# A change to a kernel

A Trainium2 kernel in Tile for eight cores. Each change is traced through the code before it is run; then its result is given, and at the end why.

## The inputs

From the reference program:

~~~python
kernel_name = 'mk_prb_d1_jaxref_r4_0041d0'
~~~

The reference program's inputs, by name, type and shape, before any split over the cores:

~~~text
L0_attn_x: bfloat16 [4, 2048, 256]
L0_attn_w_q: bfloat16 [256, 256]
L0_attn_w_k: bfloat16 [256, 256]
L0_attn_w_v: bfloat16 [256, 256]
L0_attn_w_o: bfloat16 [256, 256]
L0_ffn_weight: bfloat16 [256, 256]
L0_ffn_bias: bfloat16 [256]
L0_ffn_delta_w: bfloat16 [256, 8]
L0_ffn_delta_act: bfloat16 [1]
~~~

## The kernel

This version passes the check below.

~~~python
import math
import concourse.bass as bass
import concourse.tile as tile
from concourse import mybir
F32 = mybir.dt.float32
BF16 = mybir.dt.bfloat16
I16 = mybir.dt.int16
I32 = mybir.dt.int32
ALU = mybir.AluOpType
ACTF = mybir.ActivationFunctionType
AX = mybir.AxisListType
N_CORES = 8
HEADS, HD, D = 16, 16, 256
OWN = 1024
NKT = 16
NPAIR = 8
LN2 = math.log(2.0)
QSCALE = 0.25 * 128.0 / LN2
EXP_SCALE = LN2 / 128.0
MARGIN = 70.0
SHIFTS = (0, 43, 85)
def dve_unit(n):
    return False
def input_shard_spec():
    return {"L0_attn_x": (("core_a", "core_b"), None, None)}
def kernel(tc, ins, outs):
    nc = tc.nc
    out = outs[0]
    xf = ins["L0_attn_x"][:, :, :].flatten_outer_dims()
    pid = nc.sync.partition_id()
    cst = tc.alloc_tile_pool(name="cst", bufs=1)
    wrk = tc.alloc_tile_pool(name="wrk", bufs=3)
    pp = tc.alloc_tile_pool(name="pp", bufs=6)
    ps_s = tc.alloc_tile_pool(name="ps_s", bufs=3, space=bass.MemoryType.PSUM)
    ps_o = tc.alloc_tile_pool(name="ps_o", bufs=2, space=bass.MemoryType.PSUM)
    pools = [ps_o, ps_s, pp, wrk, cst]
    def misc_ps(shape, dtype=F32):
        return ps_o.tile(shape, dtype, tag="o", name="misc")
    x_sb = cst.tile([128, 16, D], BF16, name="x_sb")
    own0 = nc.sync.snap((pid % 2) * OWN)
    oth0 = nc.sync.snap(OWN - (pid % 2) * OWN)
    for g in range(4):
        base = own0 if g < 2 else oth0
        rows = xf[bass.ds(base + (g % 2) * 512, 512), :]
        nc.sync.dma_start(
            out=x_sb[:, g * 4 : g * 4 + 4, :],
            in_=rows.rearrange("(t p) d -> p t d", p=128),
        )
    wraw = {}
    for nm in ("w_k", "w_q", "w_v", "w_o"):
        t = cst.tile([128, 2, D], BF16, name=nm)
        nc.scalar.dma_start(out=t[:], in_=ins["L0_attn_" + nm][:, :].rearrange("(c p) i -> p c i", p=128))
        wraw[nm] = t
    wf_raw = cst.tile([128, 2, D], BF16, name="wf_raw")
    nc.gpsimd.dma_start(out=wf_raw[:], in_=ins["L0_ffn_weight"][:, :].rearrange("(c p) i -> p c i", p=128))
    dw = cst.tile([128, 2, 8], BF16, name="dw")
    nc.gpsimd.dma_start(out=dw[:], in_=ins["L0_ffn_delta_w"][:, :].rearrange("(c p) i -> p c i", p=128))
    bias_sb = cst.tile([1, D], BF16, name="bias_sb")
    nc.gpsimd.dma_start(out=bias_sb[:], in_=ins["L0_ffn_bias"][:].rearrange("(a i) -> a i", a=1))
    da = cst.tile([128, 1], BF16, name="da")
    nc.gpsimd.dma_start(out=da[:], in_=ins["L0_ffn_delta_act"][:].rearrange("(a i) -> a i", a=1).to_broadcast([128, 1]))
    ones_f = cst.tile([128, 128], F32, name="ones_f")
    nc.gpsimd.memset(ones_f[:], 1.0)
    id_f = cst.tile([128, 128], F32, name="id_f")
    nc.gpsimd.affine_select(out=id_f[:], in_=ones_f[:], compare_op=ALU.is_equal, fill=0.0, base=0,
                            pattern=[[-1, 128]], channel_multiplier=1)
    ident = cst.tile([128, 128], BF16, name="ident")
    nc.vector.tensor_copy(ident[:], id_f[:])
    eps_t = cst.tile([128, 1], F32, name="eps_t")
    nc.gpsimd.memset(eps_t[:], 1e-5)
    tiny_t = cst.tile([128, 1], F32, name="tiny_t")
    nc.gpsimd.memset(tiny_t[:], 1e-18)
    ones512 = cst.tile([128, 512], BF16, name="ones512")
    nc.gpsimd.memset(ones512[:], 1.0)
    e_k = cst.tile([128, 64], BF16, name="e_k")
    nc.gpsimd.memset(e_k[:], 0.0)
    nc.gpsimd.memset(e_k[0:1, 16:17], 1.0)
    nc.gpsimd.memset(e_k[0:1, 48:49], 1.0)
    sel = cst.tile([128, 2, 17], BF16, name="sel")
    for j in range(2):
        nc.vector.tensor_add(sel[:, j, :], ident[:, 32 * j : 32 * j + 17], ident[:, 64 + 32 * j : 64 + 32 * j + 17])
    v_sb = cst.tile([128, NKT, HEADS, 32], BF16, name="v_sb")
    nc.gpsimd.memset(v_sb[:], 1.0)
    wqt = cst.tile([128, 2, HEADS, 32], BF16, name="wqt")
    wkt = cst.tile([128, 2, HEADS, 32], BF16, name="wkt")
    nc.gpsimd.memset(wqt[:], 0.0)
    nc.gpsimd.memset(wkt[:], 0.0)
    cpl = cst.tile([128, 8, HEADS, 32], BF16, name="cpl")
    nc.gpsimd.memset(cpl[:], 0.0)
    xn_bf = cst.tile([128, 16, D], BF16, name="xn_bf")
    mv = cst.tile([128, 16, 2], F32, name="mv")
    rstd = cst.tile([128, 16], F32, name="rstd")
    nbias = cst.tile([128, 16], F32, name="nbias")
    xt = cst.tile([128, 2, 2048], BF16, name="xt")
    def layernorm(g):
        for t in range(4 * g, 4 * g + 4):
            st = wrk.tile([128, 6], F32, tag="bn", name="st")
            nc.vector.bn_stats(st[:], x_sb[:, t, :])
            nc.vector.bn_aggr(mv[:, t, :], st[:])
        sl = slice(4 * g, 4 * g + 4)
        lnv = wrk.tile([128, 4], F32, tag="lnv", name="lnv")
        nc.scalar.activation(lnv[:], mv[:, sl, 1], ACTF.Ln, bias=eps_t[:])
        nc.scalar.activation(rstd[:, sl], lnv[:], ACTF.Exp, scale=-0.5)
        nc.vector.scalar_tensor_tensor(nbias[:, sl], mv[:, sl, 0], -1.0, rstd[:, sl], op0=ALU.mult, op1=ALU.mult)
        for t in range(4 * g, 4 * g + 4):
            nc.vector.tensor_scalar(xn_bf[:, t, :], x_sb[:, t, :], rstd[:, t : t + 1], nbias[:, t : t + 1],
                                    op0=ALU.mult, op1=ALU.add)
        for fc in range(2):
            tp = misc_ps([128, 512], BF16)
            for i in range(4):
                nc.tensor.transpose(tp[:, i * 128 : (i + 1) * 128],
                                    xn_bf[:, 4 * g + i, fc * 128 : (fc + 1) * 128], ident[:])
            nc.vector.tensor_copy(xt[:, fc, g * 512 : (g + 1) * 512], tp[:])
    def transpose_w(src):
        tp = misc_ps([128, 2, D], BF16)
        for fc in range(2):
            for c in range(2):
                nc.tensor.transpose(tp[:, fc, c * 128 : (c + 1) * 128], src[:, c, fc * 128 : (fc + 1) * 128], ident[:])
        return tp
    def pad_heads(dst, tp):
        for fc in range(2):
            nc.vector.tensor_copy(dst[:, fc, :, 0:16], tp[:, fc, :].rearrange("p (h d) -> p h d", h=HEADS))
    pad_heads(wkt, transpose_w(wraw["w_k"]))
    pad_heads(wqt, transpose_w(wraw["w_q"]))
    def simple_t(nm):
        t = cst.tile([128, 2, D], BF16, name=nm + "t")
        nc.vector.tensor_copy(t[:], transpose_w(wraw[nm])[:])
        return t
    wqf = simple_t("w_q")
    wkf = simple_t("w_k")
    wvt = simple_t("w_v")
    for g in range(4):
        layernorm(g)
    k2 = cst.tile([128, HEADS, 16], F32, name="k2")
    q2 = cst.tile([128, 8, HEADS], F32, name="q2")
    def norms2(wt, t, dst):
        ps = misc_ps([128, D])
        for fc in range(2):
            nc.tensor.matmul(ps[:], lhsT=xt[:, fc, t * 128 : (t + 1) * 128], rhs=wt[:, fc, :], start=fc == 0, stop=fc == 1)
        sq = wrk.tile([128, D], F32, tag="sq", name="sq")
        nc.scalar.activation(sq[:], ps[:], ACTF.Square)
        nc.vector.tensor_reduce(dst, sq[:].rearrange("p (h d) -> p h d", h=HEADS), axis=AX.X, op=ALU.add)
    def shifts():
        kmx = cst.tile([128, HEADS], F32, name="kmx")
        nc.vector.tensor_reduce(kmx[:], k2[:], axis=AX.X, op=ALU.max)
        tp = misc_ps([16, 128])
        nc.tensor.transpose(tp[:], kmx[:], id_f[:])
        km1 = cst.tile([16, 1], F32, name="km1")
        nc.vector.tensor_reduce(km1[:], tp[:], axis=AX.X, op=ALU.max)
        kd = cst.tile([16, 16], F32, name="kd")
        nc.vector.tensor_scalar_mul(kd[:], id_f[0:16, 0:16], km1[:])
        kb = misc_ps([128, 16])
        nc.tensor.matmul(kb[:], lhsT=ones_f[0:16, :], rhs=kd[:], start=True, stop=True)
        lnk = cst.tile([128, HEADS], F32, name="lnk")
        nc.scalar.activation(lnk[:], kb[:], ACTF.Ln, bias=tiny_t[:])
        lnq = cst.tile([128, 8, HEADS], F32, name="lnq")
        nc.scalar.activation(lnq[:], q2[:], ACTF.Ln, bias=tiny_t[:])
        nc.vector.tensor_add(lnq[:], lnq[:], lnk[:].unsqueeze(1).to_broadcast([128, 8, HEADS]))
        nc.scalar.activation(lnq[:], lnq[:], ACTF.Exp, scale=0.5)
        nc.vector.tensor_scalar(cpl[:, :, :, 16], lnq[:], -1.0, 4.0 * MARGIN, op0=ALU.mult, op1=ALU.add)
    for t in range(16):
        norms2(wkf, t, k2[:, :, t])
        if t < 8:
            norms2(wqf, t, q2[:, t, :])
    shifts()
    qts, kts = [], []
    for p in range(NPAIR):
        qts.append(cst.tile([128, OWN], BF16, name=f"qt{p}"))
        kts.append(cst.tile([128, OWN], BF16, name=f"kt{p}"))
    xt_kt = xt[:].rearrange("p f (a b t) -> p f a b t", b=2, t=128)
    def proj_k(p, m, eng):
        ps = misc_ps([128, 512])
        for c in range(2):
            o = ps[64 * c : 64 * c + 64, :]
            for fc in range(2):
                nc.tensor.matmul(o, lhsT=wkt[:, fc, 2 * p : 2 * p + 2, :].rearrange("p h d -> p (h d)"),
                                 rhs=xt_kt[:, fc, 4 * m : 4 * m + 4, c, :], start=fc == 0, stop=False)
            nc.tensor.matmul(o, lhsT=e_k[:], rhs=ones512[:], start=False, stop=True)
        dst = kts[p][:, m * 512 : (m + 1) * 512]
        if eng == "act":
            nc.scalar.copy(dst, ps[:])
        else:
            nc.vector.tensor_copy(dst, ps[:])
    def proj_q(p, qb, eng):
        ps = misc_ps([128, 512])
        for c in range(2):
            o = ps[64 * c : 64 * c + 64, :]
            for fc in range(2):
                nc.tensor.matmul(o, lhsT=wqt[:, fc, 2 * p : 2 * p + 2, :].rearrange("p h d -> p (h d)"),
                                 rhs=xt[:, fc, qb * 512 : (qb + 1) * 512], start=fc == 0, stop=fc == 1)
                if fc == 1:
                    continue
                for t in range(4):
                    nc.tensor.matmul(o[:, t * 128 : (t + 1) * 128],
                                     lhsT=cpl[:, qb * 4 + t, 2 * p : 2 * p + 2, :].rearrange("p h d -> p (h d)"),
                                     rhs=ident[:], start=False, stop=False)
        dst = qts[p][:, qb * 512 : (qb + 1) * 512]
        if eng == "act":
            nc.scalar.mul(dst, ps[:], QSCALE)
        else:
            nc.vector.tensor_scalar_mul(dst, ps[:], QSCALE)
    def proj_v(k2, eng):
        ps = misc_ps([128, 2, D])
        for i in range(2):
            kt = 2 * k2 + i
            for fc in range(2):
                nc.tensor.matmul(ps[:, i, :], lhsT=xt[:, fc, kt * 128 : (kt + 1) * 128], rhs=wvt[:, fc, :],
                                 start=fc == 0, stop=fc == 1)
        src = ps[:].rearrange("p k (h d) -> p (k h) d", h=HEADS)
        dst = v_sb[:, 2 * k2 : 2 * k2 + 2, :, 0:16].rearrange("p k h d -> p (k h) d")
        if eng == "act":
            nc.scalar.copy(dst, src)
        else:
            nc.vector.tensor_copy(dst, src)
    proj_k(0, 0, "dve")
    proj_q(0, 0, "act")
    proj_k(0, 1, "act")
    for k in range(8):
        proj_v(k, "act" if k % 2 else "dve")
    wot = simple_t("w_o")
    def fp4_quant(xs, dst_q, n):
        mg = wrk.tile([128, n], I32, tag="mg", name="mg", bufs=2)
        nc.vector.tensor_single_scalar(mg[:], xs.bitcast(I32), 0x7F800000, op=ALU.bitwise_and)
        mgf = wrk.tile([128, n], F32, tag="mgf", name="mgf", bufs=2)
        nc.vector.tensor_scalar(mgf[:], mg[:].bitcast(F32), 1.0, 1.5 * 2.0**22, op0=ALU.max, op1=ALU.mult)
        nc.gpsimd.tensor_add(xs, xs, mgf[:])
        nc.gpsimd.tensor_sub(dst_q, xs, mgf[:])
    def block_scale(src3, nb, scale_out, inv_out, fac):
        am = wrk.tile([128, nb], F32, tag="am", name="am")
        nc.vector.tensor_reduce(am[:], src3, axis=AX.X, op=ALU.max, apply_absolute_value=True)
        nc.vector.tensor_scalar_max(am[:], am[:], 1e-30)
        ei = wrk.tile([128, nb], I32, tag="ei", name="ei")
        nc.vector.tensor_single_scalar(ei[:], am[:].bitcast(I32), 0x7F800000, op=ALU.bitwise_and)
        nc.vector.tensor_scalar_mul(scale_out, ei[:].bitcast(F32), 0.25)
        sf = wrk.tile([128, nb], F32, tag="sf", name="sf")
        if fac is None:
            nc.vector.tensor_copy(sf[:], scale_out)
        elif fac.shape[-1] == 1:
            nc.vector.tensor_scalar_mul(sf[:], scale_out, fac)
        else:
            nc.vector.tensor_mul(sf[:], scale_out, fac)
        nc.vector.reciprocal(inv_out, sf[:])
        return sf
    def exp2_tanh(dst, src, n):
        a = wrk.tile([128, n], F32, tag="et", name="et")
        nc.scalar.activation(a[:], src, ACTF.Exp, scale=8.0)
        nc.vector.tensor_scalar_add(a[:], a[:], 1.0)
        nc.vector.reciprocal(a[:], a[:])
        nc.vector.tensor_scalar(a[:], a[:], -LN2, 0.5 * LN2, op0=ALU.mult, op1=ALU.add)
        nc.scalar.activation(dst, a[:], ACTF.Exp)
    fac_a = cst.tile([128, 1], F32, name="fac_a")
    exp2_tanh(fac_a[:], da[:], 1)
    fac_w = cst.tile([128, 16], F32, name="fac_w")
    exp2_tanh(fac_w[:], dw[:].rearrange("p c b -> p (c b)"), 16)
    wfq = cst.tile([128, 2, D], BF16, name="wfq")
    wft = cst.tile([128, 2, D], BF16, name="wft")
    def ffn_weight():
        n = 2 * D
        w32 = wrk.tile([128, n], F32, tag="xs", name="w32", bufs=2)
        src3 = wf_raw[:].rearrange("p c (b k) -> p (c b) k", k=32)
        sc = wrk.tile([128, 16], F32, tag="sc", name="sc")
        inv = wrk.tile([128, 16], F32, tag="inv", name="inv")
        sf = block_scale(src3, 16, sc[:], inv[:], fac_w[:])
        w3 = w32[:].rearrange("p (b k) -> p b k", k=32)
        nc.vector.tensor_mul(w3, src3, inv[:].unsqueeze(2).to_broadcast([128, 16, 32]))
        nc.gpsimd.tensor_scalar(w32[:], w32[:], 6.0, -6.0, op0=ALU.min, op1=ALU.max)
        q = wrk.tile([128, n], F32, tag="q", name="q", bufs=2)
        fp4_quant(w32[:], q[:], n)
        nc.vector.tensor_scalar_mul(sf[:], sf[:], fac_a[:])
        nc.vector.tensor_mul(wfq[:].rearrange("p c (b k) -> p (c b) k", k=32), q[:].rearrange("p (b k) -> p b k", k=32),
                             sf[:].unsqueeze(2).to_broadcast([128, 16, 32]))
        nc.vector.tensor_copy(wft[:], transpose_w(wfq)[:])
    xq_t = cst.tile([128, 2, OWN], BF16, name="xq_t")
    def ffn_act(t2):
        n = 2 * D
        xs = wrk.tile([128, n], F32, tag="xs", name="xs", bufs=2)
        for i in range(2):
            t = 2 * t2 + i
            nc.gpsimd.tensor_scalar(xs[:, i * D : (i + 1) * D], x_sb[:, t, :], rstd[:, t : t + 1], nbias[:, t : t + 1],
                                    op0=ALU.mult, op1=ALU.add)
        x3 = xs[:].rearrange("p (b k) -> p b k", k=32)
        sc = wrk.tile([128, 16], F32, tag="sc", name="sc")
        inv = wrk.tile([128, 16], F32, tag="inv", name="inv")
        block_scale(x3, 16, sc[:], inv[:], fac_a[:])
        nc.gpsimd.tensor_mul(x3, x3, inv[:].unsqueeze(2).to_broadcast([128, 16, 32]))
        nc.gpsimd.tensor_scalar(xs[:], xs[:], 6.0, -6.0, op0=ALU.min, op1=ALU.max)
        q = wrk.tile([128, n], F32, tag="q", name="q", bufs=2)
        fp4_quant(xs[:], q[:], n)
        xq = wrk.tile([128, n], BF16, tag="xq", name="xq", bufs=2)
        nc.gpsimd.tensor_mul(xq[:].rearrange("p (b k) -> p b k", k=32), q[:].rearrange("p (b k) -> p b k", k=32),
                             sc[:].unsqueeze(2).to_broadcast([128, 16, 32]))
        tp = misc_ps([128, 2, D], BF16)
        for fc in range(2):
            for i in range(2):
                nc.tensor.transpose(tp[:, fc, i * 128 : (i + 1) * 128],
                                    xq[:, i * D + fc * 128 : i * D + (fc + 1) * 128], ident[:])
        nc.vector.tensor_copy(xq_t[:, :, t2 * D : (t2 + 1) * D], tp[:])
    units = [(qb, p, kt) for qb in range(2) for p in range(NPAIR) for kt in range(NKT)]
    s_tiles, p_tiles, o_tiles = {}, {}, {}
    recips = cst.tile([128, 16, 4, 2], F32, name="recips")
    lsum = cst.tile([128, 16, 4, 2], F32, name="lsum")
    attn = [cst.tile([128, 4, D], BF16, name=f"attn{qb}") for qb in range(2)]
    def emit_qk(n):
        qb, p, kt = units[n]
        c, i = kt % 2, kt // 2
        s = ps_s.tile([128, 2, 512], F32, tag="s", name="s")
        s_tiles[n] = s
        for j in range(2):
            r = slice(64 * c + 32 * j, 64 * c + 32 * j + 32)
            nc.tensor.matmul(s[:, j, :], lhsT=kts[p][r, i * 128 : (i + 1) * 128],
                             rhs=qts[p][r, qb * 512 : (qb + 1) * 512], start=True, stop=True)
    def emit_exp(n):
        s = s_tiles.pop(n)
        pt = pp.tile([128, 2, 512], BF16, tag="p", name="pt")
        nc.scalar.activation(pt[:], s[:], ACTF.Exp, scale=EXP_SCALE)
        p_tiles[n] = pt
    def emit_pv(n):
        qb, p, kt = units[n]
        c = kt % 2
        if kt == 0:
            o_tiles[(qb, p)] = ps_o.tile([128, 512], F32, tag="o", name="o_acc")
        o = o_tiles[(qb, p)]
        pt = p_tiles.pop(n)
        for j in range(2):
            r = slice(32 * (2 * c + j), 32 * (2 * c + j) + 32)
            nc.tensor.matmul(o[r, :], lhsT=v_sb[:, kt, 2 * p + j, :], rhs=pt[:, j, :],
                             start=kt < 2, stop=kt >= NKT - 2)
    def emit_norm(qb, p):
        o = o_tiles.pop((qb, p))
        osb = wrk.tile([128, 512], BF16, tag="osb", name="osb", bufs=2)
        nc.vector.tensor_copy(osb[:], o[:])
        nt = misc_ps([128, 4, 2, 17])
        for c in range(4):
            nc.tensor.matmul(nt[:, c, :, :].rearrange("p a b -> p (a b)"), lhsT=osb[:, c * 128 : (c + 1) * 128],
                             rhs=sel[:].rearrange("p a b -> p (a b)"), start=True, stop=True)
        rc = recips[:, qb * 8 + p, :, :]
        ls = lsum[:, qb * 8 + p, :, :]
        nc.vector.tensor_scalar_max(ls, nt[:, :, :, 16], 1e-36)
        nc.vector.reciprocal(rc, ls)
        nc.vector.tensor_mul(
            attn[qb][:, :, 2 * p * HD : (2 * p + 2) * HD].rearrange("p c (a b) -> p c a b", a=2),
            nt[:, :, :, 0:16], rc.unsqueeze(3).to_broadcast([128, 4, 2, 16]))
    every = [cst.tile([128, N_CORES, 4, D], BF16, name=f"every{qb}") for qb in range(2)]
    mine = [cst.tile([128, 4, D], BF16, name=f"mine{qb}") for qb in range(2)]
    out_v = out[:, :, :].flatten_outer_dims().rearrange("(r q c p) d -> q p r c d", r=N_CORES, q=2, c=4, p=128)
    def emit_out(qb):
        for c in range(4):
            tp = misc_ps([128, 2, 128], BF16)
            for fc in range(2):
                nc.tensor.transpose(tp[:, fc, :], attn[qb][:, c, fc * 128 : (fc + 1) * 128], ident[:])
            at = wrk.tile([128, 2, 128], BF16, tag="at", name="at")
            nc.vector.tensor_copy(at[:], tp[:])
            tok = slice((qb * 4 + c) * 128, (qb * 4 + c + 1) * 128)
            ps = misc_ps([128, D])
            for fc in range(2):
                nc.tensor.matmul(ps[:], lhsT=xq_t[:, fc, tok], rhs=wft[:, fc, :], start=fc == 0, stop=False)
            nc.tensor.matmul(ps[:], lhsT=ones512[0:1, 0:128], rhs=bias_sb[:], start=False, stop=False)
            for fc in range(2):
                nc.tensor.matmul(ps[:], lhsT=at[:, fc, :], rhs=wot[:, fc, :], start=False, stop=fc == 1)
            nc.vector.tensor_add(mine[qb][:, c, :], ps[:], x_sb[:, qb * 4 + c, :])
        with tc.collective(replica_groups=[list(range(N_CORES))], shared_outs=[every[qb][:]], sems=1) as cc:
            (recv,) = cc.sems
            inc = cc.remote_dma_broadcast_einops(
                every[qb][:].rearrange("p r c d -> p r (c d)"), mine[qb][:].rearrange("p c d -> p (c d)"),
                remote_sem=recv, repeat="R p f -> S p R f")
            cc.wait_inc(recv, inc, acquire=[every[qb][:]])
        for r in range(N_CORES):
            eng = (nc.sync, nc.scalar)[r % 2]
            eng.dma_start(out=out_v[qb][:, r, :, :], in_=every[qb][:, r, :, :])
    side = {}
    def at(qb, p, kt, fn):
        side.setdefault((qb, p, kt), []).append(fn)
    for p in range(1, NPAIR):
        at(0, p - 1, 3, lambda p=p: proj_k(p, 0, "dve"))
        at(0, p - 1, 5, lambda p=p: proj_k(p, 1, "dve"))
        at(0, p - 1, 7, lambda p=p: proj_q(p, 0, "dve"))
    for p in range(NPAIR):
        at(0, p, 9, lambda p=p: proj_q(p, 1, "dve"))
    at(0, 1, 11, ffn_weight)
    for t2 in range(4):
        at(0, 2 + t2, 11, lambda t2=t2: ffn_act(t2))
    LOOK = 3
    nu = len(units)
    for n in range(LOOK):
        emit_qk(n)
    for n in range(nu):
        emit_exp(n)
        if n + LOOK < nu:
            emit_qk(n + LOOK)
        emit_pv(n)
        qb, p, kt = units[n]
        for fn in side.pop((qb, p, kt), []):
            fn()
        if kt == NKT - 1:
            emit_norm(qb, p)
            if p == NPAIR - 1:
                emit_out(qb)
    for pl in pools:
        pl.release()
~~~

## The check

Each version is built for the chip and then run in the instruction-level simulator with its race detector on. The run must end, and the outputs must be finite and agree with the reference within bounds. A version can fail by a data race, a semaphore race, a deadlock, NaN or inf, wrong values, a read of memory that it has not written, or a refusal by the build. The simulator fills memory that was never written with NaN and refuses most reads of bytes that still belong to an earlier tile. Tile gives a tile its slot at its first write; tiles of one tag take their slots in the order in which the code first writes them, while other ready work may be reordered; a deadlock over slots is found when the kernel is built.

## Change 1, to the kernel above

~~~diff
--- before.py
+++ after.py
@@ -19,8 +19,10 @@
 EXP_SCALE = LN2 / 128.0
 MARGIN = 70.0
 SHIFTS = (0, 43, 85)
-def dve_unit(n):
-    return False
+Y_BIAS = 16045.7606
+D_KTS = (1, 4, 7, 10, 13)
+GROUPS5 = (((0, 2), 1), ((3, 5), 4), ((6, 8), 7), ((9, 11), 10), ((12, 14, 15), 13))
+GROUPS4 = (((0, 2, 12), 1), ((3, 5, 13), 4), ((6, 8, 14), 7), ((9, 11, 15), 10))
 def input_shard_spec():
     return {"L0_attn_x": (("core_a", "core_b"), None, None)}
 def kernel(tc, ins, outs):
@@ -30,12 +32,17 @@
     pid = nc.sync.partition_id()
     cst = tc.alloc_tile_pool(name="cst", bufs=1)
     wrk = tc.alloc_tile_pool(name="wrk", bufs=3)
-    pp = tc.alloc_tile_pool(name="pp", bufs=6)
-    ps_s = tc.alloc_tile_pool(name="ps_s", bufs=3, space=bass.MemoryType.PSUM)
-    ps_o = tc.alloc_tile_pool(name="ps_o", bufs=2, space=bass.MemoryType.PSUM)
-    pools = [ps_o, ps_s, pp, wrk, cst]
+    pp = tc.alloc_tile_pool(name="pp", bufs=7)
+    pd = tc.alloc_tile_pool(name="pd", bufs=3)
+    ps_a = tc.alloc_tile_pool(name="ps_a", bufs=2, space=bass.MemoryType.PSUM)
+    ps_d = tc.alloc_tile_pool(name="ps_d", bufs=3, space=bass.MemoryType.PSUM)
+    ps_o = tc.alloc_tile_pool(name="ps_o", bufs=1, space=bass.MemoryType.PSUM)
+    pools = [ps_o, ps_d, ps_a, pd, pp, wrk, cst]
+    nc.scalar.preload_act_table_set("natural_log_exp_and_others")
     def misc_ps(shape, dtype=F32):
-        return ps_o.tile(shape, dtype, tag="o", name="misc")
+        return ps_d.tile(shape, dtype, tag="d", name="misc")
+    def big_ps(shape):
+        return ps_a.tile(shape, F32, tag="a", name="big")
     x_sb = cst.tile([128, 16, D], BF16, name="x_sb")
     own0 = nc.sync.snap((pid % 2) * OWN)
     oth0 = nc.sync.snap(OWN - (pid % 2) * OWN)
@@ -87,7 +94,6 @@
     nc.gpsimd.memset(wkt[:], 0.0)
     cpl = cst.tile([128, 8, HEADS, 32], BF16, name="cpl")
     nc.gpsimd.memset(cpl[:], 0.0)
-    xn_bf = cst.tile([128, 16, D], BF16, name="xn_bf")
     mv = cst.tile([128, 16, 2], F32, name="mv")
     rstd = cst.tile([128, 16], F32, name="rstd")
     nbias = cst.tile([128, 16], F32, name="nbias")
@@ -102,15 +108,16 @@
         nc.scalar.activation(lnv[:], mv[:, sl, 1], ACTF.Ln, bias=eps_t[:])
         nc.scalar.activation(rstd[:, sl], lnv[:], ACTF.Exp, scale=-0.5)
         nc.vector.scalar_tensor_tensor(nbias[:, sl], mv[:, sl, 0], -1.0, rstd[:, sl], op0=ALU.mult, op1=ALU.mult)
+        xn_bf = wrk.tile([128, 4, D], BF16, tag="xn", name="xn_bf", bufs=2)
         for t in range(4 * g, 4 * g + 4):
-            nc.vector.tensor_scalar(xn_bf[:, t, :], x_sb[:, t, :], rstd[:, t : t + 1], nbias[:, t : t + 1],
+            nc.vector.tensor_scalar(xn_bf[:, t - 4 * g, :], x_sb[:, t, :], rstd[:, t : t + 1], nbias[:, t : t + 1],
                                     op0=ALU.mult, op1=ALU.add)
         for fc in range(2):
             tp = misc_ps([128, 512], BF16)
             for i in range(4):
                 nc.tensor.transpose(tp[:, i * 128 : (i + 1) * 128],
-                                    xn_bf[:, 4 * g + i, fc * 128 : (fc + 1) * 128], ident[:])
-            nc.vector.tensor_copy(xt[:, fc, g * 512 : (g + 1) * 512], tp[:])
+                                    xn_bf[:, i, fc * 128 : (fc + 1) * 128], ident[:])
+            nc.scalar.copy(xt[:, fc, g * 512 : (g + 1) * 512], tp[:])
     def transpose_w(src):
         tp = misc_ps([128, 2, D], BF16)
         for fc in range(2):
@@ -162,35 +169,34 @@
         norms2(wkf, t, k2[:, :, t])
         if t < 8:
             norms2(wqf, t, q2[:, t, :])
-    shifts()
     qts, kts = [], []
     for p in range(NPAIR):
         qts.append(cst.tile([128, OWN], BF16, name=f"qt{p}"))
         kts.append(cst.tile([128, OWN], BF16, name=f"kt{p}"))
     xt_kt = xt[:].rearrange("p f (a b t) -> p f a b t", b=2, t=128)
-    def proj_k(p, m, eng):
-        ps = misc_ps([128, 512])
-        for c in range(2):
-            o = ps[64 * c : 64 * c + 64, :]
+    def proj_k(p):
+        ps = big_ps([128, 2, 512])
+        for m in range(2):
             for fc in range(2):
-                nc.tensor.matmul(o, lhsT=wkt[:, fc, 2 * p : 2 * p + 2, :].rearrange("p h d -> p (h d)"),
-                                 rhs=xt_kt[:, fc, 4 * m : 4 * m + 4, c, :], start=fc == 0, stop=False)
-            nc.tensor.matmul(o, lhsT=e_k[:], rhs=ones512[:], start=False, stop=True)
-        dst = kts[p][:, m * 512 : (m + 1) * 512]
-        if eng == "act":
-            nc.scalar.copy(dst, ps[:])
-        else:
-            nc.vector.tensor_copy(dst, ps[:])
+                for c in range(2):
+                    nc.tensor.matmul(ps[64 * c : 64 * c + 64, m, :],
+                                     lhsT=wkt[:, fc, 2 * p : 2 * p + 2, :].rearrange("p h d -> p (h d)"),
+                                     rhs=xt_kt[:, fc, 4 * m : 4 * m + 4, c, :], start=fc == 0, stop=False)
+            for c in range(2):
+                nc.tensor.matmul(ps[64 * c : 64 * c + 64, m, :], lhsT=e_k[:], rhs=ones512[:], start=False, stop=True)
+        nc.scalar.copy(kts[p][:], ps[:].rearrange("p a b -> p (a b)"))
     def proj_q(p, qb, eng):
         ps = misc_ps([128, 512])
-        for c in range(2):
-            o = ps[64 * c : 64 * c + 64, :]
-            for fc in range(2):
+        for fc in range(2):
+            for c in range(2):
+                o = ps[64 * c : 64 * c + 64, :]
                 nc.tensor.matmul(o, lhsT=wqt[:, fc, 2 * p : 2 * p + 2, :].rearrange("p h d -> p (h d)"),
                                  rhs=xt[:, fc, qb * 512 : (qb + 1) * 512], start=fc == 0, stop=fc == 1)
-                if fc == 1:
-                    continue
-                for t in range(4):
+            if fc == 1:
+                continue
+            for t in range(4):
+                for c in range(2):
+                    o = ps[64 * c : 64 * c + 64, :]
                     nc.tensor.matmul(o[:, t * 128 : (t + 1) * 128],
                                      lhsT=cpl[:, qb * 4 + t, 2 * p : 2 * p + 2, :].rearrange("p h d -> p (h d)"),
                                      rhs=ident[:], start=False, stop=False)
@@ -199,32 +205,39 @@
             nc.scalar.mul(dst, ps[:], QSCALE)
         else:
             nc.vector.tensor_scalar_mul(dst, ps[:], QSCALE)
-    def proj_v(k2, eng):
-        ps = misc_ps([128, 2, D])
-        for i in range(2):
-            kt = 2 * k2 + i
+    def proj_v(k4):
+        ps = big_ps([128, 4, D])
+        for i in range(4):
+            kt = 4 * k4 + i
             for fc in range(2):
                 nc.tensor.matmul(ps[:, i, :], lhsT=xt[:, fc, kt * 128 : (kt + 1) * 128], rhs=wvt[:, fc, :],
                                  start=fc == 0, stop=fc == 1)
         src = ps[:].rearrange("p k (h d) -> p (k h) d", h=HEADS)
-        dst = v_sb[:, 2 * k2 : 2 * k2 + 2, :, 0:16].rearrange("p k h d -> p (k h) d")
-        if eng == "act":
-            nc.scalar.copy(dst, src)
-        else:
-            nc.vector.tensor_copy(dst, src)
-    proj_k(0, 0, "dve")
-    proj_q(0, 0, "act")
-    proj_k(0, 1, "act")
-    for k in range(8):
-        proj_v(k, "act" if k % 2 else "dve")
+        dst = v_sb[:, 4 * k4 : 4 * k4 + 4, :, 0:16].rearrange("p k h d -> p (k h) d")
+        nc.scalar.copy(dst, src)
+    v_x = cst.tile([128, len(D_KTS), 2, HEADS, 32], BF16, name="v_x")
+    def scaled_v(i):
+        for z in range(2):
+            nc.gpsimd.tensor_scalar(v_x[:, i, z, :, :], v_sb[:, D_KTS[i], :, :], 2.0 ** (-SHIFTS[z + 1] / 128.0), 0.0,
+                                    op0=ALU.mult, op1=ALU.add)
+    for k in range(4):
+        proj_v(k)
+    for i in range(len(D_KTS)):
+        scaled_v(i)
+    for p in range(NPAIR):
+        proj_k(p)
+    shifts()
+    proj_q(0, 0, "dve")
     wot = simple_t("w_o")
     def fp4_quant(xs, dst_q, n):
-        mg = wrk.tile([128, n], I32, tag="mg", name="mg", bufs=2)
+        mg = wrk.tile([128, n], I32, tag="mg", name="mg", bufs=1)
         nc.vector.tensor_single_scalar(mg[:], xs.bitcast(I32), 0x7F800000, op=ALU.bitwise_and)
-        mgf = wrk.tile([128, n], F32, tag="mgf", name="mgf", bufs=2)
+        mgf = wrk.tile([128, n], F32, tag="mgf", name="mgf", bufs=1)
         nc.vector.tensor_scalar(mgf[:], mg[:].bitcast(F32), 1.0, 1.5 * 2.0**22, op0=ALU.max, op1=ALU.mult)
         nc.gpsimd.tensor_add(xs, xs, mgf[:])
         nc.gpsimd.tensor_sub(dst_q, xs, mgf[:])
+        yield
+        yield
     def block_scale(src3, nb, scale_out, inv_out, fac):
         am = wrk.tile([128, nb], F32, tag="am", name="am")
         nc.vector.tensor_reduce(am[:], src3, axis=AX.X, op=ALU.max, apply_absolute_value=True)
@@ -261,15 +274,22 @@
         sc = wrk.tile([128, 16], F32, tag="sc", name="sc")
         inv = wrk.tile([128, 16], F32, tag="inv", name="inv")
         sf = block_scale(src3, 16, sc[:], inv[:], fac_w[:])
+        nc.vector.tensor_scalar_mul(sf[:], sf[:], fac_a[:])
         w3 = w32[:].rearrange("p (b k) -> p b k", k=32)
-        nc.vector.tensor_mul(w3, src3, inv[:].unsqueeze(2).to_broadcast([128, 16, 32]))
+        nc.gpsimd.tensor_mul(w3, src3, inv[:].unsqueeze(2).to_broadcast([128, 16, 32]))
         nc.gpsimd.tensor_scalar(w32[:], w32[:], 6.0, -6.0, op0=ALU.min, op1=ALU.max)
+        yield
+        yield
+        yield
         q = wrk.tile([128, n], F32, tag="q", name="q", bufs=2)
-        fp4_quant(w32[:], q[:], n)
-        nc.vector.tensor_scalar_mul(sf[:], sf[:], fac_a[:])
-        nc.vector.tensor_mul(wfq[:].rearrange("p c (b k) -> p (c b) k", k=32), q[:].rearrange("p (b k) -> p b k", k=32),
+        yield from fp4_quant(w32[:], q[:], n)
+        nc.gpsimd.tensor_mul(wfq[:].rearrange("p c (b k) -> p (c b) k", k=32), q[:].rearrange("p (b k) -> p b k", k=32),
                              sf[:].unsqueeze(2).to_broadcast([128, 16, 32]))
+        yield
+        yield
+        yield
         nc.vector.tensor_copy(wft[:], transpose_w(wfq)[:])
+        yield
     xq_t = cst.tile([128, 2, OWN], BF16, name="xq_t")
     def ffn_act(t2):
         n = 2 * D
@@ -278,57 +298,98 @@
             t = 2 * t2 + i
             nc.gpsimd.tensor_scalar(xs[:, i * D : (i + 1) * D], x_sb[:, t, :], rstd[:, t : t + 1], nbias[:, t : t + 1],
                                     op0=ALU.mult, op1=ALU.add)
+        yield
         x3 = xs[:].rearrange("p (b k) -> p b k", k=32)
         sc = wrk.tile([128, 16], F32, tag="sc", name="sc")
         inv = wrk.tile([128, 16], F32, tag="inv", name="inv")
         block_scale(x3, 16, sc[:], inv[:], fac_a[:])
         nc.gpsimd.tensor_mul(x3, x3, inv[:].unsqueeze(2).to_broadcast([128, 16, 32]))
         nc.gpsimd.tensor_scalar(xs[:], xs[:], 6.0, -6.0, op0=ALU.min, op1=ALU.max)
+        yield
+        yield
+        yield
         q = wrk.tile([128, n], F32, tag="q", name="q", bufs=2)
-        fp4_quant(xs[:], q[:], n)
+        yield from fp4_quant(xs[:], q[:], n)
         xq = wrk.tile([128, n], BF16, tag="xq", name="xq", bufs=2)
         nc.gpsimd.tensor_mul(xq[:].rearrange("p (b k) -> p b k", k=32), q[:].rearrange("p (b k) -> p b k", k=32),
                              sc[:].unsqueeze(2).to_broadcast([128, 16, 32]))
+        yield
+        yield
         tp = misc_ps([128, 2, D], BF16)
         for fc in range(2):
             for i in range(2):
                 nc.tensor.transpose(tp[:, fc, i * 128 : (i + 1) * 128],
                                     xq[:, i * D + fc * 128 : i * D + (fc + 1) * 128], ident[:])
         nc.vector.tensor_copy(xq_t[:, :, t2 * D : (t2 + 1) * D], tp[:])
-    units = [(qb, p, kt) for qb in range(2) for p in range(NPAIR) for kt in range(NKT)]
-    s_tiles, p_tiles, o_tiles = {}, {}, {}
+        yield
     recips = cst.tile([128, 16, 4, 2], F32, name="recips")
     lsum = cst.tile([128, 16, 4, 2], F32, name="lsum")
     attn = [cst.tile([128, 4, D], BF16, name=f"attn{qb}") for qb in range(2)]
-    def emit_qk(n):
-        qb, p, kt = units[n]
+    def qk(ps_ap, qb, p, kt, j):
         c, i = kt % 2, kt // 2
-        s = ps_s.tile([128, 2, 512], F32, tag="s", name="s")
-        s_tiles[n] = s
+        r = slice(64 * c + 32 * j, 64 * c + 32 * j + 32)
+        nc.tensor.matmul(ps_ap, lhsT=kts[p][r, i * 128 : (i + 1) * 128],
+                         rhs=qts[p][r, qb * 512 : (qb + 1) * 512], start=True, stop=True)
+    class Group:
+        def __init__(self, qb, p, akts, dkt, first, last):
+            self.qb, self.p, self.akts, self.dkt, self.first, self.last = qb, p, akts, dkt, first, last
+            self.pa, self.pd = [], None
+    groups = []
+    for b in range(16):
+        gl = GROUPS5 if b % 2 else GROUPS4
+        for gi, (ak, dk) in enumerate(gl):
+            groups.append(Group(b // NPAIR, b % NPAIR, ak, dk, gi == 0, gi == len(gl) - 1))
+    steps = [(g, a) for g in range(len(groups)) for a in range(len(groups[g].akts))]
+    a_ps, d_ps = {}, {}
+    o_tiles = {}
+    def emit_qk_a(s):
+        g, a = steps[s]
+        G = groups[g]
+        t = ps_a.tile([128, 2, 512], F32, tag="a", name="s_a")
+        a_ps[s] = t
         for j in range(2):
-            r = slice(64 * c + 32 * j, 64 * c + 32 * j + 32)
-            nc.tensor.matmul(s[:, j, :], lhsT=kts[p][r, i * 128 : (i + 1) * 128],
-                             rhs=qts[p][r, qb * 512 : (qb + 1) * 512], start=True, stop=True)
-    def emit_exp(n):
-        s = s_tiles.pop(n)
+            qk(t[:, j, :], G.qb, G.p, G.akts[a], j)
+        if a < 2:
+            t = ps_d.tile([128, 512], F32, tag="d", name="s_d")
+            d_ps[s] = t
+            qk(t[:], G.qb, G.p, G.dkt, a)
+    def emit_exp(s):
+        g, a = steps[s]
+        G = groups[g]
         pt = pp.tile([128, 2, 512], BF16, tag="p", name="pt")
-        nc.scalar.activation(pt[:], s[:], ACTF.Exp, scale=EXP_SCALE)
-        p_tiles[n] = pt
-    def emit_pv(n):
-        qb, p, kt = units[n]
-        c = kt % 2
-        if kt == 0:
-            o_tiles[(qb, p)] = ps_o.tile([128, 512], F32, tag="o", name="o_acc")
-        o = o_tiles[(qb, p)]
-        pt = p_tiles.pop(n)
-        for j in range(2):
-            r = slice(32 * (2 * c + j), 32 * (2 * c + j) + 32)
-            nc.tensor.matmul(o[r, :], lhsT=v_sb[:, kt, 2 * p + j, :], rhs=pt[:, j, :],
-                             start=kt < 2, stop=kt >= NKT - 2)
-    def emit_norm(qb, p):
+        nc.scalar.activation(pt[:], a_ps.pop(s)[:], ACTF.Exp, scale=EXP_SCALE)
+        G.pa.append(pt)
+        if a < 2:
+            if a == 0:
+                G.pd = [pd.tile([128, 2, 512], I16, tag=f"y{z}", name=f"y{z}") for z in range(3)]
+            y = G.pd
+            nc.vector.tensor_scalar(y[0][:, a, :], d_ps.pop(s)[:], Y_BIAS, 0.0, op0=ALU.add, op1=ALU.max)
+            if a == 1:
+                for z in (1, 2):
+                    nc.vector.tensor_single_scalar(y[z][:], y[0][:], SHIFTS[z], op=ALU.add)
+    def emit_pv(g):
+        G = groups[g]
+        if G.first:
+            o_tiles[(G.qb, G.p)] = ps_o.tile([128, 512], F32, tag="o", name="o_acc")
+        o = o_tiles[(G.qb, G.p)]
+        ops = [(v_sb[:, kt], pt[:]) for kt, pt in zip(G.akts, G.pa)]
+        d = D_KTS.index(G.dkt)
+        for z in range(3):
+            ops.append((v_sb[:, G.dkt] if z == 0 else v_x[:, d, z - 1], G.pd[z][:].bitcast(BF16)))
+        n = len(ops)
+        for k, (v, pt) in enumerate(ops):
+            c = k % 2
+            for j in range(2):
+                r = slice(32 * (2 * c + j), 32 * (2 * c + j) + 32)
+                nc.tensor.matmul(o[r, :], lhsT=v[:, 2 * G.p + j, :], rhs=pt[:, j, :],
+                                 start=G.first and k < 2, stop=G.last and k >= n - 2)
+        G.pa, G.pd = [], None
+    def norm_copy(qb, p):
         o = o_tiles.pop((qb, p))
         osb = wrk.tile([128, 512], BF16, tag="osb", name="osb", bufs=2)
         nc.vector.tensor_copy(osb[:], o[:])
+        return osb
+    def norm_rest(qb, p, osb):
         nt = misc_ps([128, 4, 2, 17])
         for c in range(4):
             nc.tensor.matmul(nt[:, c, :, :].rearrange("p a b -> p (a b)"), lhsT=osb[:, c * 128 : (c + 1) * 128],
@@ -343,21 +404,23 @@
     every = [cst.tile([128, N_CORES, 4, D], BF16, name=f"every{qb}") for qb in range(2)]
     mine = [cst.tile([128, 4, D], BF16, name=f"mine{qb}") for qb in range(2)]
     out_v = out[:, :, :].flatten_outer_dims().rearrange("(r q c p) d -> q p r c d", r=N_CORES, q=2, c=4, p=128)
-    def emit_out(qb):
-        for c in range(4):
-            tp = misc_ps([128, 2, 128], BF16)
-            for fc in range(2):
-                nc.tensor.transpose(tp[:, fc, :], attn[qb][:, c, fc * 128 : (fc + 1) * 128], ident[:])
-            at = wrk.tile([128, 2, 128], BF16, tag="at", name="at")
-            nc.vector.tensor_copy(at[:], tp[:])
-            tok = slice((qb * 4 + c) * 128, (qb * 4 + c + 1) * 128)
-            ps = misc_ps([128, D])
-            for fc in range(2):
-                nc.tensor.matmul(ps[:], lhsT=xq_t[:, fc, tok], rhs=wft[:, fc, :], start=fc == 0, stop=False)
-            nc.tensor.matmul(ps[:], lhsT=ones512[0:1, 0:128], rhs=bias_sb[:], start=False, stop=False)
-            for fc in range(2):
-                nc.tensor.matmul(ps[:], lhsT=at[:, fc, :], rhs=wot[:, fc, :], start=False, stop=fc == 1)
-            nc.vector.tensor_add(mine[qb][:, c, :], ps[:], x_sb[:, qb * 4 + c, :])
+    def out_tile(qb, c):
+        tp = misc_ps([128, 2, 128], BF16)
+        for fc in range(2):
+            nc.tensor.transpose(tp[:, fc, :], attn[qb][:, c, fc * 128 : (fc + 1) * 128], ident[:])
+        at = wrk.tile([128, 2, 128], BF16, tag="at", name="at")
+        nc.vector.tensor_copy(at[:], tp[:])
+        yield
+        tok = slice((qb * 4 + c) * 128, (qb * 4 + c + 1) * 128)
+        ps = misc_ps([128, D])
+        for fc in range(2):
+            nc.tensor.matmul(ps[:], lhsT=xq_t[:, fc, tok], rhs=wft[:, fc, :], start=fc == 0, stop=False)
+        nc.tensor.matmul(ps[:], lhsT=ones512[0:1, 0:128], rhs=bias_sb[:], start=False, stop=False)
+        for fc in range(2):
+            nc.tensor.matmul(ps[:], lhsT=at[:, fc, :], rhs=wot[:, fc, :], start=False, stop=fc == 1)
+        nc.vector.tensor_add(mine[qb][:, c, :], ps[:], x_sb[:, qb * 4 + c, :])
+        yield
+    def send(qb):
         with tc.collective(replica_groups=[list(range(N_CORES))], shared_outs=[every[qb][:]], sems=1) as cc:
             (recv,) = cc.sems
             inc = cc.remote_dma_broadcast_einops(
@@ -365,35 +428,53 @@
                 remote_sem=recv, repeat="R p f -> S p R f")
             cc.wait_inc(recv, inc, acquire=[every[qb][:]])
         for r in range(N_CORES):
-            eng = (nc.sync, nc.scalar)[r % 2]
-            eng.dma_start(out=out_v[qb][:, r, :, :], in_=every[qb][:, r, :, :])
-    side = {}
-    def at(qb, p, kt, fn):
-        side.setdefault((qb, p, kt), []).append(fn)
-    for p in range(1, NPAIR):
-        at(0, p - 1, 3, lambda p=p: proj_k(p, 0, "dve"))
-        at(0, p - 1, 5, lambda p=p: proj_k(p, 1, "dve"))
-        at(0, p - 1, 7, lambda p=p: proj_q(p, 0, "dve"))
-    for p in range(NPAIR):
-        at(0, p, 9, lambda p=p: proj_q(p, 1, "dve"))
-    at(0, 1, 11, ffn_weight)
-    for t2 in range(4):
-        at(0, 2 + t2, 11, lambda t2=t2: ffn_act(t2))
-    LOOK = 3
-    nu = len(units)
-    for n in range(LOOK):
-        emit_qk(n)
-    for n in range(nu):
-        emit_exp(n)
-        if n + LOOK < nu:
-            emit_qk(n + LOOK)
-        emit_pv(n)
-        qb, p, kt = units[n]
-        for fn in side.pop((qb, p, kt), []):
-            fn()
-        if kt == NKT - 1:
-            emit_norm(qb, p)
-            if p == NPAIR - 1:
-                emit_out(qb)
+            nc.sync.dma_start(out=out_v[qb][:, r, :, :], in_=every[qb][:, r, :, :])
+    def side_work():
+        for b in range(1, 16):
+            if b >= 9 and b < 13:
+                yield from out_tile(0, b - 9)
+            if b == 13:
+                send(0)
+                yield
+            proj_q(b % NPAIR, b // NPAIR, "dve")
+            yield "block"
+            if b == 1:
+                yield from ffn_weight()
+            if 2 <= b < 6:
+                yield from ffn_act(b - 2)
+        while True:
+            yield "block"
+    side = side_work()
+    E = mybir.EngineType
+    ns = len(steps)
+    with tc.manual_schedule(engines={E.PE, E.Activation, E.DVE}):
+        emit_qk_a(0)
+        pending = None
+        blocked = False
+        for s in range(ns):
+            if s + 1 < ns:
+                emit_qk_a(s + 1)
+            emit_exp(s)
+            g, a = steps[s]
+            G = groups[g]
+            if G.first and a == 0:
+                blocked = False
+            if a == 1 and g > 0:
+                if pending is not None:
+                    norm_rest(*pending)
+                    pending = None
+                emit_pv(g - 1)
+                P = groups[g - 1]
+                if P.last:
+                    pending = (P.qb, P.p, norm_copy(P.qb, P.p))
+            elif not blocked and pending is None:
+                blocked = next(side) == "block"
+        emit_pv(len(groups) - 1)
+        P = groups[-1]
+        norm_rest(P.qb, P.p, norm_copy(P.qb, P.p))
+        for c in range(4):
+            for _ in out_tile(1, c):
+                pass
+    send(1)
     for pl in pools:
         pl.release()
~~~

### Trace

1. Hunks in order.
 - Constants: `dve_unit` goes; `Y_BIAS`, `D_KTS`, `GROUPS5`, `GROUPS4` come.
 - Pools: `pp` 7, new `pd` 3; PSUM becomes `ps_a` 2, `ps_d` 3, `ps_o` 1. A table preload is added. `misc_ps` moves to tag "d", and `big_ps` uses tag "a".
 - `layernorm`: `xn_bf` becomes a `wrk` tile with 2 bufs; the evacuation moves to ScalarE.
 - `proj_k`, `proj_v`: two-bank tiles and one copy each. `proj_q`: loops interchanged.
 - `v_x`, `scaled_v`: new scaled copies of V. `shifts()` moves later. All `proj_k` calls run up front; only `proj_q(0, 0)` does.
 - `fp4_quant`, `ffn_weight`, `ffn_act`, `out_tile` become generators.
 - Attention: groups of two or three exact key tiles plus one int16 approximated tile (`y0`, `y1`, `y2`).
 - Loop: `side_work` is pulled by `next(side)` under `tc.manual_schedule` for PE, Activation and DVE.

2. PSUM space. Tag "a" holds 2*512*4 = 4096 bytes, two banks, times 2 = 4 banks. Tag "d" takes 3 banks and "o" takes 1. The total is 8, exactly the 8 banks of 2 KiB that the Trainium skill's PSUM page gives.

3. SBUF space, per partition, small tiles padded to 32 bytes.
 - `cst` through `lnq`: 58944. `qts` and `kts` 32768 make 91712; `v_x` 5*2*16*32*2 = 10240 makes 101952; `wot`, `fac_a`, `fac_w`, `wfq`, `wft` make 105120; `xq_t` 109216; `recips`, `lsum` 110240; `attn` 114336; `every` 32768 makes 147104; `mine` 151200.
 - `wrk`: `xn` 4096, `sq` 3072, `mg` and `mgf` 4096, `xs` 4096, `q` 4096, `xq` 2048, `osb` 2048, `at` 1536, small tags 1344: 26432.
 - `pp` 7*2048 = 14336; `pd` 3 tags*3*2048 = 18432.
 - Sum 210400 against about 208 KiB = 212992 (the skill's SBUF page). It fits by about 2,400 bytes.

4. Do the slots of "a" and "d" close under a fixed order? `emit_qk_a(s + 1)` takes the "a" slot of s-1, whose `emit_exp(s - 1)` was emitted one trip before. Of "d", s and s+1 hold at most two, and a misc tile takes the third and is evacuated in the same call. No cycle here.

5. Are `pp` and `pd` deep enough? `emit_pv(g - 1)` comes at a == 1 of group g. Live then: at most 3 `pt` of g-1 and 2 of g, 5 of 7. Each y tag has 2 live of 3. `o_acc` has one slot: `norm_copy` is emitted with the last PV of a block, before the first PV of the next. These close.

6. Accumulation in `o`. For a group with n = 5, k = 0..4 alternates c = 0,1,0,1,0; `start=G.first and k < 2` starts each 32-row quadrant once per block, and k = 3, 4 stop both c. Each quadrant has its own bits by the PSUM page, so one start does not clear another's. `sel` sums rows 32j + i and 64 + 32j + i (i = 0..16), so the c split is free. Closed.

7. Approximation. 128*log2(3) is about 203 and 16256 - 16045.76 is about 210, so the three copies sum to about one exponential. `SHIFTS` 43 and 85 are undone by 2^(-43/128) and 2^(-85/128) in `v_x`, its ones columns included. Each of 0..15 occurs once in `GROUPS4` and once in `GROUPS5`. Closed.

8. Who writes `qts[p]`? Up front only `proj_q(0, 0, "dve")`. The others come from `side_work`: `proj_q(b % NPAIR, b // NPAIR, "dve")` followed by `yield "block"`. Does each arrive before block b's first QK? That QK is emitted by `emit_qk_a(s + 1)` at the last step of block b-1.

9. Block 0 (`GROUPS4`, steps 0 to 11). At s = 0, g = 0, a = 0, the `elif` runs `next(side)`: b = 1, `proj_q(1, 0)`, returning "block". `blocked` stays True until s = 12. `qts[1]` is written long before s = 11 emits block 1's first QK. Good.

10. Block 1 (`GROUPS5`: groups 4 to 8, of 2, 2, 2, 2, 3 steps, s = 12 to 22).
 - s = 12, a = 0: `blocked = False`; call 1.
 - s = 13, a = 1: `emit_pv(3)`; group 3 is last, so `pending` is set.
 - s = 14, a = 0: `pending` is set, so no call.
 - s = 15: `norm_rest`, `pending = None`, `emit_pv(4)`.
 - s = 16: call 2. s = 18: call 3. s = 20: call 4. s = 17, 19, 21 are a == 1.
 - s = 22, a = 2: `emit_qk_a(23)` comes first, then call 5.
 Four calls therefore precede the emission of block 2's first QK.

11. How many calls does `proj_q(2, 0)` need? After "block" the generator enters `if b == 1: yield from ffn_weight()`. Its yields: three after the clamp, two from `fp4_quant`, three after the `wfq` multiply, one after `wft`: nine. Calls 1 to 9 stop at these; call 10 ends `ffn_weight`, goes to b = 2 and runs `proj_q(2, 0, "dve")`. Call 4 reaches only the first yield inside `fp4_quant`.

12. The read. Step 23 is group 9, the first of block 2 (qb = 0, p = 2). `emit_qk_a(23)` executes `rhs=qts[p][r, qb * 512 : (qb + 1) * 512]`, that is `qts[2][r, 0:512]`. No instruction has written `qts[2]` in program order: it comes only from `cst.tile(...)`, and no memset covers it. PE is among the manually ordered engines, and the dependency tracker orders accesses as traced, so the later write is a write after this read and cannot supply it.

13. Could calls later catch up? Call 5 falls at s = 22 after the QK. Block 2 (`GROUPS4`) offers calls at group 0 a = 0, group 1 a = 2, group 2 a = 0 and 2, and group 3 a = 0: five. Call 10 is the fifth of these, in group 3 of block 2, nearly a whole block late. So all of block 2's earlier QKs read unwritten bytes too, and later pairs slip likewise as `ffn_act` adds yields of its own.

14. Remaining places. `ffn_act` is also pushed back, as are `out_tile(0, ·)` and possibly `send(0)`, in the same way. `send(1)` comes after the last `out_tile(1, c)`, which is in order. `mg` and `mgf` with one buffer are each consumed before the next generator starts. `scaled_v` reads `v_sb` after `proj_v` and stays in SBUF, legal for GpSimd. Nothing earlier than step 12 fails on the printed lines.

15. Weighing. The certain fault is the QK of block 2 reading `qts[2]` before its first write, on every schedule. It would show as a refusal of an unwritten or slotless tile, or otherwise as NaN from never-written memory; the first description is a read of memory that was never written. The forecast is that the change fails so.

Verdict before the run: it reads memory that it has not written, or goes out of bounds (chance of passing: 4 in 100).

### Result

The version read memory that it had not written, or went out of bounds.

~~~text
concourse.bass_interp.WorkerFailure: Worker process crashed during simulation: 1 (exit code 1), 2 (exit code 1), 3 (exit code 1), 4 (exit code 1), 5 (exit code 1), 6 (exit code 1), 7 (exit code 1), 8 (exit code 1)
Worker 1 raised RuntimeError: Attempt to read data for sbuf tensor qt2_487 (id: 88) accessed memory that's uninitialized
(The other workers' errors are in this exception's `raised`, and on stderr.)
~~~

## Trying a fix

Steps 10 to 13 found it: `qt2_487` is `qts[2]`, read by the last trip of block 1, six pulls before its `proj_q`. The repair emits each next `proj_q` at block start. Similarly, `out_tile(0, 0)` was placed before `norm_rest` of pair 7; a gate now holds it.

~~~diff
--- before.py
+++ after.py
@@ -431,18 +431,14 @@
             nc.sync.dma_start(out=out_v[qb][:, r, :, :], in_=every[qb][:, r, :, :])
     def side_work():
-        for b in range(1, 16):
-            if b >= 9 and b < 13:
-                yield from out_tile(0, b - 9)
-            if b == 13:
-                send(0)
-                yield
-            proj_q(b % NPAIR, b // NPAIR, "dve")
-            yield "block"
-            if b == 1:
-                yield from ffn_weight()
-            if 2 <= b < 6:
-                yield from ffn_act(b - 2)
+        yield from ffn_weight()
+        for t2 in range(4):
+            yield from ffn_act(t2)
+        while (G.qb, G.p) < (1, 1):
+            yield
+        for c in range(4):
+            yield from out_tile(0, c)
+        send(0)
         while True:
-            yield "block"
+            yield
     side = side_work()
     E = mybir.EngineType
@@ -451,5 +447,4 @@
         emit_qk_a(0)
         pending = None
-        blocked = False
         for s in range(ns):
             if s + 1 < ns:
@@ -459,5 +454,7 @@
             G = groups[g]
             if G.first and a == 0:
-                blocked = False
+                nb = G.qb * NPAIR + G.p + 1
+                if nb < 16:
+                    proj_q(nb % NPAIR, nb // NPAIR, "dve")
             if a == 1 and g > 0:
                 if pending is not None:
@@ -468,6 +465,6 @@
                 if P.last:
                     pending = (P.qb, P.p, norm_copy(P.qb, P.p))
-            elif not blocked and pending is None:
-                blocked = next(side) == "block"
+            elif pending is None:
+                next(side)
         emit_pv(len(groups) - 1)
         P = groups[-1]
~~~

Every `qts` half is now written a block before its first QK. The FFN needs 45 pulls; blocks 0 to 7 offer 47. The gate opens in block 9, after pair 7's `norm_rest` in block 8, and the nine pulls up to `send(0)` end in block 10. Misc tiles still close over three "d" slots. The risks left are the collective inside `tc.manual_schedule` and the accuracy of the int16 exponential. Chance of passing: 77 in 100.

The patched version passed the check.

The pass confirms that each Q projection now precedes its first QK; nothing was run on a chip. The patch cures the fault and gives up the `blocked` pacing. One claim of the try is false: "`out_tile(0, 0)` was placed before `norm_rest` of pair 7". In the failing version the slipped pulls put it in block 13, long after that `norm_rest`. The gate guards the new pull order, in which pull 46 falls in block 7, before that `norm_rest`; no run tested it alone. "Every `qts` half is now written a block before its first QK" is also too wide: each `proj_q` in the loop is emitted in the first step of the block before, ten or eleven steps ahead of the QK, and the first half of `qts[0]` is written just before the loop.

## Why change 1 failed

The deciding rule comes from the code and the message: program order defines the writer, and here none precedes the read. Before the change, `at(0, p - 1, 7, ...)` and `at(0, p, 9, ...)` tied each Q projection after the up-front `proj_q(0, 0, "act")` to a fixed unit ahead of its reader, whatever other side work there was. A chip would be harmed too: the code has the matmul multiply leftover SBUF bytes into the scores.

The trace in hindsight. Steps 11 and 12 decided it. Recounted, the nine yields, the calls at s = 12, 16, 18 and 20, the SBUF sum of 210400 bytes and five calls in block 2, with call 10 at s = 32, all hold. One detail of step 6 is false: the last group of every block has three exact tiles, so n = 6 and the stops fall at k = 4 and 5, not at k = 3 and 4 of a group with n = 5; both c are still stopped, so its conclusion stands.

The result settles the doubt left in step 15: the simulator refused the read as uninitialized rather than letting NaN spread. Step 13's delay of later pairs, and step 14's remark that `out_tile(0, ...)` and possibly `send(0)` slip, are not tested by the failing run, which stops at the read of `qts[2]`. By the same count `send(0)` is not merely late: the pulls end in block 15 at `proj_q` for b = 11, so it is never emitted.

In the patched version the Q projections no longer wait behind `ffn_weight`, `ffn_act` and `out_tile(0, ...)`. The generator holds `out_tile(0, ...)` until `(G.qb, G.p)` reaches `(1, 1)`, and `send(0)` is emitted in block 10.

To carry over. When required producers are put into a generator pulled a limited number of times per block, count the yields before each producer against the pulls available before its first consumer is emitted.
